# A change to a kernel

A Trainium2 kernel in raw Bass. Each change is traced through the code before it is run; then its result is given, and at the end why.

## The kernel

This version passes the check below. Parts that the changes do not touch are left out, as marked.

~~~python
from contextlib import ExitStack
import concourse.bass as bass
from concourse import mybir
ALU = mybir.AluOpType
ACT = mybir.ActivationFunctionType
AX_X = mybir.AxisListType.X
F32 = mybir.dt.float32
F32R = mybir.dt.float32r
U32 = mybir.dt.uint32
P = 128
D = 256
KD = D // P
NQ = 256
QT = NQ // P
NCTX = 4096
CT = NCTX // P
NT = CT + QT
H = 16
DH = 64
INNER = H * DH
NPASS = H // 2
NU = NT // 2
STEPS = NPASS * NU
# ... lines 24 to 42 left out
        self.c, self.per, self.i, self.ring = c, per, i, ring or per
# ... lines 44 to 90 left out
def perceiver_kernel(nc, a, out):
    with ExitStack() as outer:
        def sem(name):
            return outer.enter_context(nc.semaphore(name))
        def keep(name, shape, dt=F32):
            return outer.enter_context(nc.sbuf_tensor(name, shape, dt))
        x_res = keep("x_res", [P, QT, D])
        ident = keep("ident", [P, P])
        ones = keep("ones", [P, P])
# ... lines 100 to 102 left out
        with ExitStack() as inner:
            def hold(name, shape, dt=F32):
                return inner.enter_context(nc.sbuf_tensor(name, shape, dt))
# ... lines 106 to 108 left out
            tile_mask = hold("tile_mask", [P, NT])
            minus_bound = hold("minus_bound", [P, 1])
            xn = hold("xn", [P, NT, KD, 2, P], F32R)
            prepare(nc, sem, a, x_res, ident, ones, neg_half, w_raw[0], w_pair[0], q_parts, tile_mask, minus_bound, xn)
            attention(nc, sem, a, x_res, ident, ones, neg_half, w_raw, w_pair, q_parts, tile_mask, minus_bound, xn, fw, ew)
        with ExitStack() as scope:
            ew.rest(lambda name, shape, dt=F32: scope.enter_context(nc.sbuf_tensor(name, shape, dt)))
            performer(nc, sem, a, x_res, ident, neg_half, fw, ew)
            experts(nc, sem, a, x_res, ident, neg_half, ew)
        store_result(nc, sem, out, x_res)
def prepare(nc, sem, a, x_res, ident, ones, neg_half, w_raw, w_pair, q_parts, tile_mask, minus_bound, xn):
    groups = NG + 1
    ctx_rows = a["ctx_1024"].rearrange("o (g j p) d -> g p (o j) d", p=P, j=GT)
    with ExitStack() as ctx:
        def sb(name, shape, dt=F32):
            return ctx.enter_context(nc.sbuf_tensor("p_" + name, shape, dt))
        def ring(n, name, shape, dt=F32):
            return [sb(f"{name}{b}", shape, dt) for b in range(n)]
# ... lines 127 to 167 left out
        block = ctx.enter_context(nc.Block())
        @block.sync
        def _(sp):
            sp.dma_start(x_res[:], a["x"].rearrange("o (j p) d -> p (o j) d", p=P)).then_inc(x_in, 16)
            sp.dma_start(rows[1][:], ctx_rows[0]).then_inc(rows_in[1], 16)
            sp.dma_start(rows[2][:], ctx_rows[1]).then_inc(rows_in[2], 16)
            sp.dma_start(rows[0][:], ctx_rows[2]).then_inc(rows_in[0], 16)
            for n in range(groups):
                if n >= 1 and n + 3 < groups:
                    sp.wait_ge(z_done, n + 1)
                    sp.dma_start(rows[n % 3][:], ctx_rows[n + 2]).then_inc(rows_in[n % 3], 16)
        @block.gpsimd
        def _(pool):
            nc.gpsimd.memset(ident[:], 0.0).then_inc(ident_zeroed, 1)
            nc.gpsimd.memset(neg_half[:], -0.5).then_inc(const_done, 1)
            nc.gpsimd.memset(ones[:], 1.0).then_inc(const_done, 1)
            pool.wait_ge(ident_zeroed, 1)
            nc.gpsimd.affine_select(out=ident[:], in_=ident[:], compare_op=ALU.not_equal, fill=1.0,
# ... lines 186 to 193 left out
            def weights_lo():
                pool.wait_ge(w_hi, 1)
                nc.gpsimd.tensor_tensor(w_pair[:, :, 1, :], w_raw[:], w_pair[:, :, 0, :].bitcast(F32),
                                        ALU.subtract).then_inc(w_lo, 1)
# ... lines 198 to 203 left out
            nc.gpsimd.tensor_tensor(wq[:, :, 1, :], wq_raw, wq[:, :, 0, :].bitcast(F32), ALU.subtract).then_inc(wq_lo, 1)
# ... lines 205 to 214 left out
        def _(act):
            act.dma_start(wq_raw, a["L0_xattn_Wq"].rearrange("(k p) n -> p k n", p=P)).then_inc(wq_in, 16)
            with nc.allow_non_contiguous_dma(reason="a vector onto partitions"):
                for n, name in enumerate(("ln_l_g", "ln_l_b", "ln_x_g", "ln_x_b")):
                    act.dma_start(gains[:, n // 2, n % 2, :], a["L0_xattn_" + name].rearrange("(k p) -> p k", p=P)).then_inc(gains_in, 16)
                for n, name in enumerate(("qn_g", "kn_g")):
                    act.dma_start(gq[:, n, :], a["L0_xattn_" + name].partition_broadcast(P)).then_inc(gq_in, 16)
                    for c in range(2):
                        act.dma_start(gq_col[c * DH:(c + 1) * DH, n:n + 1], a["L0_xattn_" + name].rearrange("(p o) -> p o", o=1)).then_inc(gq_in, 16)
# ... lines 224 to 226 left out
            def affine_and_hi(n):
# ... lines 228 to 231 left out
                for k in range(KD):
                    last = nc.scalar.activation(u[n % 2][:, k, 0:t].rearrange("p t n -> p (t n)"), zt_ps[n % 2][:, k, 0:t * P],
                                                ACT.Identity, scale=gains[:, which, 0, k:k + 1], bias=gains[:, which, 1, k:k + 1])
                last.then_inc(u_done, 1)
                act.wait_ge(u_done, n + 1)
                for k in range(KD):
                    last = nc.scalar.activation(parts_of(n)[:, 0:t, k, 0, :], u[n % 2][:, k, 0:t], ACT.Copy)
                last.then_inc(hi_done, 1)
            def squares(j):
# ... lines 241 to 243 left out
                nc.scalar.activation(q_sq.rearrange("p h d -> p (h d)"), q_ps[:, j, :], ACT.Square,
                                     scale=DH ** -0.5).then_inc(q_sq_done, 1)
            def weights_hi():
                act.wait_ge(w_in, 32)
                nc.scalar.activation(w_pair[:, :, 0, :], w_raw[:], ACT.Copy).then_inc(w_hi, 1)
            def keep_qt(c):
                act.wait_ge(qt_done, c + 1)
                nc.scalar.activation(q_parts[:, 2 * c:2 * c + 2, 0, :], qt_of(c), ACT.Copy, scale=gqk_col[:]).then_inc(qt_hi, 1)
            act.wait_ge(wq_in, 16)
            nc.scalar.activation(wq[:, :, 0, :], wq_raw, ACT.Copy).then_inc(wq_hi, 1)
# ... lines 254 to 256 left out
            weights_hi()
# ... lines 258 to 271 left out
        def _(dve):
# ... lines 273 to 288 left out
            def normalise(n, src):
                b = n % 2
                dve.wait_ge(root_done, n + 1)
                if n >= 2:
                    dve.wait_ge(zt_done, n - 1)
                for j in range(tiles_of(n)):
                    last = nc.vector.tensor_scalar(z[b][:, j, :], src[:, j, :], mean_var[b][:, j, 0:1],
                                                   rstd[b][:, j:j + 1], ALU.subtract, ALU.mult)
                last.then_inc(z_done, 1)
            def lo(n):
                b, t = n % 2, tiles_of(n)
                dve.wait_ge(hi_done, n + 1)
                for k in range(KD):
                    last = nc.vector.tensor_tensor(parts_of(n)[:, 0:t, k, 1, :], u[b][:, k, 0:t], parts_of(n)[:, 0:t, k, 0, :].bitcast(F32), ALU.subtract)
# ... lines 303 to 311 left out
            def scale_queries(j):
                dve.wait_ge(q_rms_done, j + 1)
                nc.vector.tensor_tensor(qn[:, j, :, :], q_ps[:, j, :].rearrange("p (h d) -> p h d", d=DH),
                                        q_rms[:, j, :].unsqueeze(2).to_broadcast([P, H, DH]), ALU.mult).then_inc(qn_done, 1)
            def qt_lo_part(c):
                dve.wait_ge(qt_hi, c + 1)
                nc.vector.scalar_tensor_tensor(q_parts[:, 2 * c:2 * c + 2, 1, :], qt_of(c),
                                               gqk_col[:], q_parts[:, 2 * c:2 * c + 2, 0, :].bitcast(F32),
                                               ALU.mult, ALU.subtract).then_inc(qt_lo, 1)
            dve.wait_ge(x_in, 16)
            for j in range(QT):
                link(nc.vector.bn_stats(first_stats[:, j, :], x_res[:, j, :]))
# ... lines 324 to 326 left out
            for j in range(QT):
                link(nc.vector.tensor_scalar(z[1][:, j, :], x_res[:, j, :], first_mv[:, j, 0:1],
                                             first_rstd[:, j:j + 1], ALU.subtract, ALU.mult))
            statistics(0, z[1])
            statistics(1, arrived(1))
            normalise(0, z[1])
            link(nc.vector.memset(tile_mask[:, 0:QT], 1.0))
            normalise(1, rows[1])
            statistics(2, arrived(2))
            normalise(2, rows[2])
# ... lines 337 to 339 left out
            normalise(3, rows[0])
            dve.wait_ge(gq_in, 16 * 6)
            nc.vector.scalar_tensor_tensor(gqk_col[:], gq_col[:, 0:1], DH ** -0.5, gq_col[:, 1:2], ALU.mult, ALU.mult).then_inc(col_done, 1)
            link(nc.vector.scalar_tensor_tensor(gqk[:], gq[:, 0, :], DH ** -0.5, gq[:, 1, :], ALU.mult, ALU.mult))
            statistics(4, arrived(4))
            link(nc.vector.scalar_tensor_tensor(bound[:, 0:DH], gqk[:], -1.0, gqk[:], ALU.mult, ALU.max))
            lo(2)
            mean_squares(0)
            normalise(4, rows[1])
# ... lines 349 to 351 left out
            normalise(5, rows[2])
            link(nc.vector.reduce_max(bound[:, DH:DH + 1], bound[:, 0:DH], AX_X))
# ... lines 354 to 356 left out
            normalise(6, rows[0])
            link(nc.vector.tensor_scalar(bound[:, DH + 1:DH + 2], bound[:, DH:DH + 1], float(DH), -EXP_ROOM, ALU.mult, ALU.add))
            statistics(7, arrived(7))
            link(nc.vector.tensor_scalar(minus_bound[:], bound[:, DH + 1:DH + 2], 0.0, -1.0, ALU.max, ALU.mult))
            scale_queries(1)
            lo(5)
            normalise(7, rows[1])
            dve.wait_ge(mask_in, 16)
            link(nc.vector.tensor_copy(tile_mask[:, QT:NT], mask_raw[:]))
            statistics(8, arrived(8))
            lo(6)
            normalise(8, rows[2])
# ... lines 369 to 375 left out
        def _(pe):
            def transposes(n):
# ... lines 378 to 380 left out
                for k in range(KD):
                    for j in range(tiles_of(n)):
                        last = nc.tensor.transpose(zt_ps[n % 2][:, k, j * P:(j + 1) * P],
                                                   z[n % 2][:, j, k * P:(k + 1) * P], ident[:])
# ... lines 385 to 391 left out
            for j in range(QT):
                for c in range(INNER // 512):
                    last = part_products(nc, q_ps[:, j, c * 512:(c + 1) * 512],
                                         lambda k, s: xn[:, j, k, s, :],
                                         lambda k, s: wq[:, k, s, c * 512:(c + 1) * 512])
                last.then_inc(q_done, 1)
                transposes(3 + j)
            for n in range(5, 8):
                transposes(n)
            def transpose_queries(c):
                for g in range(2 * c, 2 * c + 2):
                    for j in range(QT):
                        last = nc.tensor.transpose(qt_of(c)[:, g % 2, j * P:(j + 1) * P],
                                                   qn[:, j, 2 * g:2 * g + 2].rearrange("p c d -> p (c d)"), ident[:])
                last.then_inc(qt_done, 1)
            pe.wait_ge(qn_done, QT)
            transpose_queries(0)
            transpose_queries(1)
            transposes(8)
            transpose_queries(2)
            transpose_queries(3)
def part_products(nc, out, stationary, moving, kd=KD):
    terms = [(k, s, m) for k in range(kd) for s, m in ((0, 0), (0, 1), (1, 0))]
    for n, (k, s, m) in enumerate(terms):
# ... lines 416 to 422 stand in the diff
        k_sq = ring(2, "k_sq", [P, 2, 2, DH])
        k_ss = ring(2, "k_ss", [P, 2, 2])
        k_rms = ring(2, "k_rms", [P, 2, 2])
# ... lines 426 to 452 stand in the diff
                for s in range(2):
                    sp.dma_start(w_raw[g % 2][:, :, s * P:(s + 1) * P], wkv_view(a)[g, s]).then_inc(w_in[g % 2], 16)
            def load_wout(g):
                sp.dma_start(wout[g % 2][:], a["L0_xattn_Wout"][g * P:(g + 1) * P, :]).then_inc(wout_in[g % 2], 16)
            sp.dma_start(bout[:], a["L0_xattn_bout"].partition_broadcast(P)).then_inc(bout_in, 16)
            load_weights(1)
            load_wout(0)
            load_wout(1)
            for name, tile in fw.w.items():
                sp.dma_start(tile[:], a["L0_attn_" + name].rearrange("(k p) n -> p k n", p=P)).then_inc(fw.w_in, 16)
            with nc.allow_non_contiguous_dma(reason="a vector onto partitions"):
                for name, tile in fw.columns.items():
                    sp.dma_start(tile[:], a["L0_attn_" + name].rearrange("(k p) -> p k", p=P)).then_inc(fw.bias_in, 16)
            for name, tile in fw.spread.items():
                sp.dma_start(tile[:], a["L0_attn_" + name].partition_broadcast(P)).then_inc(fw.bias_in, 16)
            sp.dma_start(ew.w1_raw[0][:], a["ffn_W1"][0].rearrange("(k p) f -> p k f", p=P)).then_inc(ew.w1_in[0], 16)
            sp.dma_start(ew.w2_raw[0][:], a["ffn_W2"][0].rearrange("(t p) n -> p t n", p=P)).then_inc(ew.w2_in[0], 16)
            sp.dma_start(ew.b1[:], a["ffn_b1"]).then_inc(ew.b1_in, 16)
            sp.wait_ge(fw.blocks_zeroed, 1)
            for h in range(H // KD):
                sp.dma_start(fw.proj_bd[DHP * h:DHP * (h + 1), h, :], a["L0_attn_proj"]).then_inc(fw.proj_in, 16)
            for g in range(2, NPASS):
# ... lines 475 to 481 stand in the diff
            def project(n):
                g, b = n // NU, n % 2
                if n % NU == 0 and g:
                    pe.wait_ge(w_lo, g)
                if n >= 2:
                    pe.wait_ge(kn_done, n - 1)
                    pe.wait_ge(v_kept, n - 1)
                for i in range(2):
                    last = part_products(nc, kv_ps[b][:, i, :], lambda k, s: xn[:, 2 * (n % NU) + i, k, s, :],
                                         lambda k, s: w_pair[g % 2][:, k, s, :])
# ... lines 492 to 565 stand in the diff
                act.wait_ge(kv_done, n + 1)
                if n >= 2:
                    act.wait_ge(ss_done, n - 1)
                nc.scalar.activation(k_sq[n % 2][:].rearrange("p i c d -> p i (c d)"), kv_ps[n % 2][:, :, 0:P], ACT.Square,
                                     scale=DH ** -0.5).then_inc(sq_done, 1)
            def keep_v(n):
                if n >= V_RING:
                    act.wait_ge(pv_done, n - V_RING + 1)
                for i in range(2):
                    t = 2 * (n % NU) + i
                    last = nc.scalar.activation(v[n % V_RING][:, i].rearrange("p c d -> p (c d)"), kv_ps[n % 2][:, i, P:2 * P],
                                                ACT.Copy, scale=tile_mask[:, t:t + 1])
                last.then_inc(v_kept, 1)
            def keep_kt(n):
# ... lines 580 to 615 stand in the diff
                dve.wait_ge(rms_done, n + 1)
                dve.wait_ge(v_kept, n + 1)
                if n >= 2:
                    dve.wait_ge(kt_done, n - 1)
                nc.vector.scalar_tensor_tensor(kn[n % 2][:], k_rms[n % 2][:].unsqueeze(3).to_broadcast([P, 2, 2, DH]), 1.0 / RMS_FLOOR,
                                               kv_ps[n % 2][:, :, 0:P].rearrange("p i (c d) -> p i c d", d=DH),
# ... lines 622 to 641 stand in the diff
                    dve.wait_ge(rms_done, n - 1)
# ... lines 643 to 687 stand in the diff
                pool.wait_ge(ss_done, n + 1)
                if n >= 2:
                    pool.wait_ge(kn_done, n - 1)
                nc.gpsimd.tensor_tensor(k_rms[n % 2][:].rearrange("p i c -> p (i c)"), k_ss[n % 2][:].rearrange("p i c -> p (i c)"),
                                        neg_half[:, 0:4], ALU.pow).then_inc(rms_done, 1)
            def weights_lo(g):
                pool.wait_ge(w_hi, g)
                nc.gpsimd.tensor_tensor(w_pair[g % 2][:, :, 1, :], w_raw[g % 2][:], w_pair[g % 2][:, :, 0, :].bitcast(F32),
                                        ALU.subtract).then_inc(w_lo, 1)
            nc.gpsimd.memset(fw.proj_bd[:], 0.0).then_inc(fw.blocks_zeroed, 1)
            nc.gpsimd.memset(fw.diag_bd[:], 0.5 * DHP ** -0.5).then_inc(fw.blocks_started, 1)
            nc.gpsimd.memset(fw.pair_mask[:], 1.0).then_inc(fw.blocks_started, 1)
            for n in range(STEPS):
                root(n)
                g, u = (n - 2) // NU, (n - 2) % NU
                if 0 <= g < NPASS - 1 and u == 7:
                    weights_lo(g + 1)
                if n == 20:
                    pool.wait_ge(fw.blocks_started, 2)
                    for k, (tile, pattern, rows) in enumerate(((fw.diag_bd, [[-DHP, H // KD]], DHP), (fw.pair_mask, [[-M, 2], [0, VW]], M))):
                        nc.gpsimd.affine_select(out=tile[:], in_=tile[:], compare_op=ALU.is_ge, fill=0.0, base=0,
                                                pattern=pattern, channel_multiplier=1).then_inc(fw.blocks_half, 1)
                        pool.wait_ge(fw.blocks_half, 1 + k)
                        nc.gpsimd.affine_select(out=tile[:], in_=tile[:], compare_op=ALU.is_ge, fill=0.0, base=rows - 1,
                                                pattern=[[-s, c] for s, c in pattern], channel_multiplier=-1).then_inc(fw.blocks_done, 1)
def row_norm(nc, dve, own, eps_done, root_done, src, dst, stats, mean_var, var_eps, rstd):
    for j in range(QT):
        last = nc.vector.bn_stats(stats[:, j, :], src[:, j, :])
# ... lines 716 to 718 left out
        last = nc.vector.bn_aggr(mean_var[:, j, :], stats[:, j, :])
# ... lines 720 to 723 left out
    for j in range(QT):
        last = nc.vector.tensor_scalar(dst[:, j, :], src[:, j, :], mean_var[:, j, 0:1], rstd[:, j:j + 1],
                                       ALU.subtract, ALU.mult)
    return last
def performer(nc, sem, a, x_res, ident, neg_half, fw, ew):
    HH = H // KD
    with ExitStack() as ctx:
        def sb(name, shape, dt=F32):
            return ctx.enter_context(nc.sbuf_tensor("f_" + name, shape, dt))
        w, columns, spread = fw.w, fw.columns, fw.spread
        stats, mean_var, var_eps, rstd = sb("stats", [P, QT, 6]), sb("mean_var", [P, QT, 2]), sb("var_eps", [P, QT]), sb("rstd", [P, QT])
        z, zt = sb("z", [P, QT, D]), sb("zt", [P, KD, NQ])
        proj_bd, diag_bd, pair_mask = fw.proj_bd, fw.diag_bd, fw.pair_mask
        qk_t = sb("qk_t", [P, 2, KD, 2, NQ], F32R)
        proj_p = sb("proj_p", [P, 2, HH * M], F32R)
        qk_sq = sb("qk_sq", [P, 2, KD, NQ])
# ... lines 740 to 745 left out
        qp_t = sb("qp_t", [PAIR, NPAIR * NQ])
        inverse = sb("inverse", [P, QT, H])
        o, o_t, h_t = sb("o", [P, QT, H, DHP]), sb("o_t", [P, KD, NQ]), sb("h_t", [P, KD, NQ])
        y = sb("y", [P, QT, D])
        ps = ctx.enter_context(nc.psum_tensor("f_ps", [P, 8, 512], F32))
# ... lines 751 to 755 left out
        less_done, exp_done, feats_done = sem("f_less_done"), sem("f_exp_done"), sem("f_feats_done")
# ... lines 757 to 760 left out
        block = ctx.enter_context(nc.Block())
        @block.sync
        def _(sp):
            sp.dma_start(ew.w1_raw[1][:], a["ffn_W1"][1].rearrange("(k p) f -> p k f", p=P)).then_inc(ew.w1_in[1], 16)
            sp.dma_start(ew.w2_raw[1][:], a["ffn_W2"][1].rearrange("(t p) n -> p t n", p=P)).then_inc(ew.w2_in[1], 16)
        @block.gpsimd
        def _(pool):
# ... lines 768 to 772 left out
            nc.gpsimd.tensor_tensor(ew.w1_first[:, :, 1, :], ew.w1_raw[0][:], ew.w1_first[:, :, 0, :].bitcast(F32),
                                    ALU.subtract).then_inc(ew.w1_lo, 1)
        @block.tensor
        def _(pe):
            pe.wait_ge(z_done, 1)
            for k in range(KD):
                for j in range(QT):
                    last = nc.tensor.transpose(ps[:, k, j * P:(j + 1) * P], z[:, j, k * P:(k + 1) * P], ident[:])
# ... lines 781 to 783 left out
            def transposed(n, name):
                for half in range(KD):
                    for k in range(KD):
                        last = nc.tensor.matmul(ps[:, 4 + 2 * n + half, 0:NQ], w[name][:, k, half * P:(half + 1) * P],
# ... lines 788 to 790 left out
            for j in range(QT):
                for k in range(KD):
                    last = nc.tensor.matmul(ps[:, 2 + j, 0:D], zt[:, k, j * P:(j + 1) * P], w["Wv"][:, k, :],
# ... lines 794 to 799 left out
            for n in range(2):
                pe.wait_ge(qk_lo, (n + 1) * KD)
                for j in range(QT):
                    for half in range(KD):
                        bank = ps[:, 4 * n + 2 * j + half]
                        part_products(nc, bank[:, 0:HH * M], lambda k, s: qk_t[:, n, half, s, j * P:(j + 1) * P],
                                      lambda k, s: proj_p[:, s, :], 1)
                        last = nc.tensor.matmul(bank[:, HH * M:HH * M + HH], qk_sq[:, n, half, j * P:(j + 1) * P],
# ... lines 808 to 810 left out
            for g in range(NPAIR):
                for j in range(QT):
                    at = g * NQ + j * P
                    last = nc.tensor.transpose(ps[0:PAIR, at // 512, at % 512:at % 512 + P],
                                               feats[:, 0, j, g * PAIR:(g + 1) * PAIR], ident[:])
# ... lines 816 to 825 left out
            for j in range(QT):
                for g in range(NPAIR):
                    last = nc.tensor.matmul(ps[:, 6 + j, g * 2 * VW:(g + 1) * 2 * VW], qp_t[:, g * NQ + j * P:g * NQ + (j + 1) * P],
# ... lines 829 to 831 left out
            for k in range(KD):
                for j in range(QT):
                    last = nc.tensor.transpose(ps[:, k, j * P:(j + 1) * P],
                                               o[:, j].rearrange("p h d -> p (h d)")[:, k * P:(k + 1) * P], ident[:])
            last.then_inc(ot_done, 1)
            pe.wait_ge(ot_kept, 1)
            for half in range(KD):
                for k in range(KD):
                    last = nc.tensor.matmul(ps[:, 2 + half, 0:NQ], w["Wo"][:, k, half * P:(half + 1) * P], o_t[:, k, :],
# ... lines 841 to 843 left out
            for j in range(QT):
                for k in range(KD):
                    last = nc.tensor.matmul(ps[:, 4 + j, 0:D], h_t[:, k, j * P:(j + 1) * P], w["Wfc"][:, k, :],
# ... lines 847 to 849 left out
        def _(act):
            act.wait_ge(ew.w1_in[0], 16)
            nc.scalar.activation(ew.w1_first[:, :, 0, :], ew.w1_raw[0][:], ACT.Copy).then_inc(ew.w1_hi, 1)
            act.wait_ge(ew.w2_in[0], 16)
            nc.scalar.activation(ew.w2_first[:, :, 0, :], ew.w2_raw[0][:], ACT.Copy).then_inc(ew.w2_hi, 1)
            act.wait_ge(fw.bias_in, 16 * 5)
            for n, name in enumerate(("bq", "bk")):
                for half in range(KD):
                    act.wait_ge(qk_done, n * KD + half + 1)
                    nc.scalar.activation(qk_t[:, n, half, 0, :], ps[:, 4 + 2 * n + half, 0:NQ], ACT.Identity,
                                         bias=columns[name][:, half:half + 1])
                    nc.scalar.activation(qk_sq[:, n, half, :], ps[:, 4 + 2 * n + half, 0:NQ], ACT.Square,
                                         bias=columns[name][:, half:half + 1]).then_inc(qk_kept, 1)
            for n in range(2):
                side = feats[:, n].rearrange("p j m -> p (j m)")
                act.wait_ge(less_done, n + 1)
                nc.scalar.activation(side, side, ACT.Exp).then_inc(exp_done, 1)
            act.wait_ge(qp_done, 1)
            nc.scalar.activation(qp_t[:], ps[0:PAIR, 0:4].rearrange("p b n -> p (b n)"), ACT.Copy).then_inc(qp_kept, 1)
            act.wait_ge(ht_done, 1)
            for half in range(KD):
                last = nc.scalar.activation(h_t[:, half, :], ps[:, 2 + half, 0:NQ], ACT.Identity,
                                            bias=columns["bo"][:, half:half + 1])
            last.then_inc(ht_kept, 1)
        @block.vector
        def _(dve):
            row_norm(nc, dve, own, eps_done, root_done, x_res, z, stats, mean_var, var_eps, rstd).then_inc(z_done, 1)
# ... lines 877 to 882 left out
            nc.vector.tensor_copy(zt[:], ps[:, 0:KD, 0:NQ]).then_inc(zt_kept, 1)
# ... lines 884 to 887 left out
            nc.vector.tensor_tensor(proj_p[:, 1, :], flat, proj_p[:, 0, :].bitcast(F32), ALU.subtract).then_inc(proj_scaled, 1)
            link(nc.vector.memset(v_one[:], 1.0))
            dve.wait_ge(fw.bias_in, 16 * 5)
            def lo_parts(n, name):
                for half in range(KD):
                    dve.wait_ge(qk_kept, n * KD + half + 1)
                    nc.vector.scalar_tensor_tensor(qk_t[:, n, half, 1, :], ps[:, 4 + 2 * n + half, 0:NQ], columns[name][:, half:half + 1],
                                                   qk_t[:, n, half, 0, :].bitcast(F32), ALU.add, ALU.subtract).then_inc(qk_lo, 1)
            lo_parts(0, "bq")
            dve.wait_ge(v_done, 1)
            for j in range(QT):
                last = nc.vector.tensor_tensor(v_one[:, j, :, 0:DHP], ps[:, 2 + j, 0:D].rearrange("p (h d) -> p h d", d=DHP),
                                               spread["bv"][:].rearrange("p (h d) -> p h d", d=DHP), ALU.add)
# ... lines 901 to 907 left out
            def subtract(n, most):
                link(nc.vector.tensor_tensor(less[:, n], ps[:, 4 * n:4 * n + 4, HH * M:HH * M + HH], most, ALU.add))
                nc.vector.tensor_tensor(feats[:, n].rearrange("p j (k h m) -> p (j k) h m", k=KD, m=M), exponents(n),
                                        less[:, n].unsqueeze(3).to_broadcast([P, QT * KD, HH, M]), ALU.subtract).then_inc(less_done, 1)
            def finish(n):
                dve.wait_ge(exp_done, n + 1)
                nc.vector.tensor_scalar(feats[:, n], feats[:, n], FEAT_EPS, M ** -0.5, ALU.add, ALU.mult).then_inc(feats_done, 1)
            link(highest(0))
            subtract(0, top[:, 0])
# ... lines 917 to 923 left out
            subtract(1, top[:, 1])
            finish(1)
            dve.wait_ge(ew.w2_hi, 1)
            nc.vector.tensor_tensor(ew.w2_first[:, :, 1, :], ew.w2_raw[0][:], ew.w2_first[:, :, 0, :].bitcast(F32),
                                    ALU.subtract).then_inc(ew.w2_lo, 1)
            dve.wait_ge(fw.blocks_done, 2)
            dve.wait_ge(context_done, 1)
            nc.vector.tensor_tensor(kv_ctx[:], ps[0:PAIR, 4, 0:NPAIR * 2 * VW].rearrange("p (g n) -> p g n", g=NPAIR),
                                    pair_mask[:].rearrange("p c n -> p (c n)").unsqueeze(1).to_broadcast([PAIR, NPAIR, 2 * VW]),
                                    ALU.mult).then_inc(context_kept, 1)
            dve.wait_ge(o_ready, 1)
            sums = ps[:, 6:8, 0:H * VW].rearrange("p j (h d) -> p j h d", d=VW)
            link(nc.vector.reciprocal(inverse[:], sums[:, :, :, DHP]))
            for j in range(QT):
                last = nc.vector.tensor_tensor(o[:, j], sums[:, j, :, 0:DHP], inverse[:, j].unsqueeze(2).to_broadcast([P, H, DHP]), ALU.mult)
            last.then_inc(o_kept, 1)
            dve.wait_ge(ot_done, 1)
            nc.vector.tensor_copy(o_t[:], ps[:, 0:KD, 0:NQ]).then_inc(ot_kept, 1)
            dve.wait_ge(fc_done, 1)
            link(nc.vector.tensor_tensor(y[:], ps[:, 4:6, 0:D], spread["bfc"][:].unsqueeze(1).to_broadcast([P, QT, D]), ALU.add))
            for j in range(QT):
                last = nc.vector.scalar_tensor_tensor(x_res[:, j, :], y[:, j, :], 0.0, x_res[:, j, :], ALU.max, ALU.add)
            link(last)
def experts(nc, sem, a, x_res, ident, neg_half, ew):
# ... lines 948 to 951 left out
    with ExitStack() as ctx:
        def sb(name, shape, dt=F32):
            return ctx.enter_context(nc.sbuf_tensor("e_" + name, shape, dt))
# ... lines 955 to 993 left out
        def _(sp):
            sp.dma_start(wg[:], a["L0_ffn_Wg"].rearrange("(k p) e -> p k e", p=P)).then_inc(wg_in, 16)
            sp.dma_start(b2[:], a["ffn_b2"]).then_inc(b2_in, 16)
            def load(t):
                e = bass.ds(t.n, 1)
                sp.wait_ge(w1_lo, t.n - 1)
                sp.dma_start(w1_raw[t.slot][:], a["ffn_W1"][e].rearrange("e (k p) f -> p (e k) f", p=P)).then_inc(w1_in[t.slot], 16)
                sp.wait_ge(w2_lo, t.n - 1)
                sp.dma_start(w2_raw[t.slot][:], a["ffn_W2"][e].rearrange("e (t p) n -> p (e t) n", p=P)).then_inc(w2_in[t.slot], 16)
            run(sp, load, 2, E1, 2)
        @block.gpsimd
        def _(pool):
# ... lines 1006 to 1008 left out
            def lo1(t):
                pool.wait_ge(w1_hi, t.n + 1)
                nc.gpsimd.tensor_tensor(w1[t.slot][:, :, 1, :], w1_raw[t.slot][:], w1[t.slot][:, :, 0, :].bitcast(F32),
                                        ALU.subtract).then_inc(w1_lo, 1)
# ... lines 1013 to 1019 left out
        def _(pe):
# ... lines 1021 to 1042 left out
            def down(t):
# ... lines 1044 to 1047 left out
                for half in range(2):
                    pe.wait_ge(act_lo, t.n * 2 + (1 + half))
# ... lines 1050 to 1074 left out
        def _(act):
            def hi1(t):
# ... lines 1077 to 1079 left out
                nc.scalar.activation(w1[t.slot][:, :, 0, :], w1_raw[t.slot][:], ACT.Copy).then_inc(w1_hi, 1)
            def hi2(t):
# ... lines 1082 to 1084 left out
                nc.scalar.activation(w2[t.slot][:, :, 0, :], w2_raw[t.slot][:], ACT.Copy).then_inc(w2_hi, 1)
# ... lines 1086 to 1100 left out
            nc.scalar.activation(zp[:, :, 0, :], zt[:], ACT.Copy).then_inc(zp_hi, 1)
            act.wait_ge(neg_done, 1)
            for j in range(QT):
                last = nc.scalar.activation(gate_exp[:, j, :], gate_ps[:, j * E:(j + 1) * E], ACT.Exp,
                                            bias=neg_top[:, j:j + 1], accum_out=gate_sum[:, j:j + 1])
# ... lines 1106 to 1111 left out
        def _(dve):
            row_norm(nc, dve, own, eps_done, root_done, x_res, z, stats, mean_var, var_eps, rstd).then_inc(z_done, 1)
# ... lines 1114 to 1118 left out
            def lo2(t):
                dve.wait_ge(w2_hi, t.n + 1)
                nc.vector.tensor_tensor(w2[t.slot][:, :, 1, :], w2_raw[t.slot][:], w2[t.slot][:, :, 0, :].bitcast(F32), ALU.subtract).then_inc(w2_lo, 1)
            def split_act(t):
                for half in range(2):
                    tiles = slice(half * FH, (half + 1) * FH)
                    dve.wait_ge(silu_done, t.n * BANKS + (half + 1) * (BANKS // 2))
                    if t.c >= 1:
                        dve.wait_ge(down_done, t.n * 2 + (half - 1))
                    nc.vector.tensor_copy(act_p[:, 0, tiles], act_f[:, tiles]).then_inc(act_hi, 1)
                    dve.wait_ge(act_hi, t.n * 2 + (1 + half))
                    nc.vector.tensor_tensor(act_p[:, 1, tiles], act_f[:, tiles], act_p[:, 0, tiles].bitcast(F32), ALU.subtract).then_inc(act_lo, 1)
            def add(t):
# ... lines 1132 to 1146 left out
            nc.vector.tensor_tensor(zp[:, :, 1, :], zt[:], zp[:, :, 0, :].bitcast(F32), ALU.subtract).then_inc(zp_done, 1)
# ... lines 1148 to 1181 left out
def store_result(nc, sem, out, x_res):
    with ExitStack() as ctx:
# ... lines 1184 to 1186 left out
        def _(sp):
            sp.dma_start(out.rearrange("o (j p) d -> p (o j) d", p=P), x_res[:]).then_inc(stored, 16)
            sp.wait_ge(stored, 16)
# ... lines 1190 to 1211 left out
~~~

## The check

Each version is built for the chip and then run in the instruction-level simulator with its race detector on. The run must end, and the outputs must be finite and agree with the reference within bounds. A version can fail by a data race, a semaphore race, a deadlock, NaN or inf, wrong values, a read of memory that it has not written, or a refusal by the build. The simulator fills memory that was never written with NaN and refuses most reads of bytes that still belong to an earlier tile. The race detector takes semaphore waits and drains, with what follows from them, as order. Queue order serves between TensorE's matmuls and transposes, except in the row-tile case below; on another engine it does not order a compute instruction's write after an earlier compute instruction's read, whatever the distance. It also counts as data races, when nothing orders them, two engines on one PSUM bank and 32-partition quadrant, reads included; two matmuls from different row tiles of one tiling mode into one bank and quadrant; and two Pool instructions in which different Q7 cores both read or both write the same 16 partitions, the cores being counted from each operand's start partition. A wait on an engine's compute instruction covers its earlier compute instructions. Most reads of SBUF or PSUM bytes last written under another tensor's name are refused, padding included.

## Change 1, to the kernel above

~~~diff
--- before.py
+++ after.py
@@ -416,7 +416,8 @@
         last = nc.tensor.matmul(out, stationary(k, s), moving(k, m), start=n == 0, stop=n == len(terms) - 1)
     return last
 def attention(nc, sem, a, x_res, ident, ones, neg_half, w_raw, w_pair, q_parts, tile_mask, minus_bound, xn, fw, ew):
-    V_RING = 4
+    V_RING = 6
+    P_RING = 4
     with ExitStack() as ctx:
         def ring(n, name, shape, dt=F32):
             return [ctx.enter_context(nc.sbuf_tensor(f"{name}{b}", shape, dt)) for b in range(n)]
@@ -426,27 +427,30 @@
         kn = ring(2, "kn", [P, 2, 2, DH])
         kt = ring(2, "kt", [P, 2, 2 * P], F32R)
         v = ring(V_RING, "v", [P, 2, 2, DH])
-        probs = ring(2, "probs", [P, 2, 2, NQ])
-        probs_sum = ring(1, "probs_sum", [P, 2, NQ])[0]
+        probs = ring(P_RING, "probs", [P, 2, 2, NQ])
+        probs_sum = ring(2, "probs_sum", [P, 2, NQ])
         heads_out = ring(1, "heads_out", [P, NQ])[0]
-        inverse = ring(1, "inverse", [P, 2, QT])[0]
+        inverse = ring(1, "inverse", [P, NQ])[0]
         wout = ring(2, "wout", [P, D])
         bout = ring(1, "bout", [P, D])[0]
         kv_ps = [ctx.enter_context(nc.psum_tensor(f"kv_ps{b}", [P, 2, 2 * P], F32)) for b in range(2)]
-        kt_ps = ctx.enter_context(nc.psum_tensor("kt_ps", [P, 512], F32))
-        s_ps = [ctx.enter_context(nc.psum_tensor(f"s_ps{c}", [P, 2, NQ], F32)) for c in range(2)]
-        o_ps = [ctx.enter_context(nc.psum_tensor(f"o_ps{b}", [P, 512], F32)) for b in range(2)]
-        sum_ps = ctx.enter_context(nc.psum_tensor("sum_ps", [P, 2, NQ], F32))
+        s_ps = [[ctx.enter_context(nc.psum_tensor(f"s_ps{h}{c}", [P, 2, NQ], F32)) for c in range(2)] for h in range(2)]
+        o_ps = [ctx.enter_context(nc.psum_tensor(f"o_ps{b}", [P, 2, NQ], F32)) for b in range(2)]
         w_in, w_hi, w_lo = [sem(f"w_next_in{b}") for b in range(2)], sem("w_next_hi"), sem("w_next_lo")
         wout_in, bout_in, bout_added = [sem(f"wout_in{b}") for b in range(2)], sem("bout_in"), sem("bout_added")
         kv_done, sq_done, ss_done, rms_done = sem("kv_done"), sem("sq_done"), sem("ss_done"), sem("rms_done")
         v_kept, kn_done, kt_done, kt_hi, kt_lo = sem("v_kept"), sem("kn_done"), sem("kt_done"), sem("kt_hi"), sem("kt_lo")
         s_done, exp_done, sum_done, pv_done = sem("s_done"), sem("exp_done"), sem("sum_done"), sem("pv_done")
-        out_kept, totals_done, inverse_done, y_done, y_added = (
-            sem("out_kept"), sem("totals_done"), sem("inverse_done"), sem("y_done"), sem("y_added"))
+        totals_done, inverse_done, out_kept, y_done, y_added = (
+            sem("totals_done"), sem("inverse_done"), sem("out_kept"), sem("y_done"), sem("y_added"))
         block = ctx.enter_context(nc.Block())
         def exists(n):
             return 0 <= n < STEPS
+        def kt_ps(n):
+            return s_ps[0][n % 2][:].rearrange("p i q -> p (i q)")[:, 0:2 * P]
+        def ended(m):
+            g = (2 * m + 2) // NU - 1
+            return g if 0 <= g < NPASS and ((g + 1) * NU - 1) // 2 == m else None
         @block.sync
         def _(sp):
             def load_weights(g):
@@ -475,7 +479,7 @@
                 if g >= 3:
                     sp.wait_ge(w_lo, g - 2)
                 load_weights(g)
-                sp.wait_ge(y_done, 2 * (g - 1))
+                sp.wait_ge(y_done, g - 1)
                 load_wout(g)
         @block.tensor
         def _(pe):
@@ -492,74 +496,67 @@
                 last.then_inc(kv_done, 1)
             def transpose_k(n):
                 pe.wait_ge(kn_done, n + 1)
-                if n:
-                    pe.wait_ge(kt_lo, n)
+                if n >= 2:
+                    pe.wait_ge(exp_done, 2 * (n - n % 2 - 2) + 1 + n % 2)
                 for i in range(2):
-                    last = nc.tensor.transpose(kt_ps[:, i * P:(i + 1) * P], kn[n % 2][:, i].rearrange("p c d -> p (c d)"), ident[:])
+                    last = nc.tensor.transpose(kt_ps(n)[:, i * P:(i + 1) * P], kn[n % 2][:, i].rearrange("p c d -> p (c d)"), ident[:])
                 last.then_inc(kt_done, 1)
             def scores(n):
                 g, b = n // NU, n % 2
-                pe.wait_ge(kt_lo, n + 1)
-                if n:
-                    pe.wait_ge(exp_done, 2 * n)
+                pe.wait_ge(kt_lo, n - n % 2 + 2)
+                if n >= 2:
+                    pe.wait_ge(exp_done, 2 * (n - 1))
                 for i in range(2):
                     for t, (s, m) in enumerate(((0, 0), (0, 1), (1, 0))):
                         for c in range(2):
                             half = slice(c * DH, (c + 1) * DH)
-                            last = nc.tensor.matmul(s_ps[c][:, i, :], kt[b][half, s, i * P:(i + 1) * P],
+                            last = nc.tensor.matmul(s_ps[b][c][:, i, :], kt[b][half, s, i * P:(i + 1) * P],
                                                     q_parts[half, g, m, :], start=t == 0, stop=t == 2)
                             if i == 1 and t == 2:
                                 last.then_inc(s_done, 1)
             def weight_v(n):
                 g, u = n // NU, n % NU
                 if u == 0 and g >= 2:
-                    pe.wait_ge(y_added, 2 * (g - 1))
+                    pe.wait_ge(y_added, g - 1)
                 pe.wait_ge(exp_done, 2 * n + 2)
                 for i in range(2):
                     for c in range(2):
-                        last = nc.tensor.matmul(o_ps[g % 2][c * DH:(c + 1) * DH, 0:NQ], v[n % V_RING][:, i, c, :],
-                                                probs[n % 2][:, i, c, :], start=u == 0 and i == 0,
+                        last = nc.tensor.matmul(o_ps[g % 2][c * DH:(c + 1) * DH, 0, :], v[n % V_RING][:, i, c, :],
+                                                probs[n % P_RING][:, i, c, :], start=u == 0 and i == 0,
                                                 stop=u == NU - 1 and i == 1, skip_group_check=True)
                 last.then_inc(pv_done, 1)
             def totals(g):
-                pe.wait_ge(out_kept, g + 1)
                 pe.wait_ge(sum_done, 2 * (g + 1) * NU)
                 for c in range(2):
-                    for j in range(QT):
-                        last = nc.tensor.matmul(o_ps[g % 2][:, c * QT + j:c * QT + j + 1], probs_sum[:, c, j * P:(j + 1) * P],
-                                                ones[:, 0:1], start=True, stop=True)
+                    last = nc.tensor.matmul(o_ps[g % 2][c * DH:(c + 1) * DH, 1, :], ones[:, 0:DH], probs_sum[g % 2][:, c, :],
+                                            start=True, stop=True)
                 last.then_inc(totals_done, 1)
-            def project_out(g, c):
-                if c == 0:
-                    pe.wait_ge(wout_in[g % 2], 16 * (g // 2 + 1))
-                    pe.wait_ge(inverse_done, g + 1)
-                else:
-                    pe.wait_ge(y_added, 2 * g + 1)
-                half = slice(c * DH, (c + 1) * DH)
+            def project_out(g):
+                pe.wait_ge(wout_in[g % 2], 16 * (g // 2 + 1))
+                pe.wait_ge(out_kept, g + 1)
                 for j in range(QT):
-                    last = nc.tensor.matmul(o_ps[g % 2][:, j * D:(j + 1) * D], heads_out[half, j * P:(j + 1) * P],
-                                            wout[g % 2][half, :], start=True, stop=True)
+                    last = nc.tensor.matmul(o_ps[g % 2][:, j, :], heads_out[:, j * P:(j + 1) * P], wout[g % 2][:], start=True, stop=True)
                 last.then_inc(y_done, 1)
-            for n in range(-2, STEPS + 1):
-                if exists(n + 2):
-                    project(n + 2)
-                if exists(n + 1):
-                    transpose_k(n + 1)
-                if exists(n):
-                    scores(n)
-                if exists(n - 1):
-                    weight_v(n - 1)
-                g, u = n // NU - 1, n % NU
-                if 0 <= g < NPASS - 1:
-                    if u == 2:
-                        totals(g)
-                    if u == 3:
-                        project_out(g, 0)
-                    if u == 5:
-                        project_out(g, 1)
+            for m in range(-1, STEPS // 2 + 1):
+                a = 2 * m
+                for n in (a, a + 1):
+                    if exists(n):
+                        transpose_k(n)
+                for n in (a + 2, a + 3):
+                    if exists(n):
+                        project(n)
+                if ended(m - 3) is not None:
+                    project_out(ended(m - 3))
+                for n in (a, a + 1):
+                    if exists(n):
+                        scores(n)
+                for n in (a - 2, a - 1):
+                    if exists(n):
+                        weight_v(n)
+                if ended(m - 2) is not None:
+                    totals(ended(m - 2))
             totals(NPASS - 1)
-            project_out(NPASS - 1, 0)
-            project_out(NPASS - 1, 1)
+            project_out(NPASS - 1)
         @block.scalar
         def _(act):
             def square(n):
@@ -580,36 +577,32 @@
                 act.wait_ge(kt_done, n + 1)
                 if n >= 2:
                     act.wait_ge(s_done, 2 * (n - 1))
-                nc.scalar.activation(kt[n % 2][:, 0, :], kt_ps[:, 0:2 * P], ACT.Copy).then_inc(kt_hi, 1)
+                nc.scalar.activation(kt[n % 2][:, 0, :], kt_ps(n), ACT.Copy).then_inc(kt_hi, 1)
             def weights(n):
-                if n >= 2:
-                    act.wait_ge(pv_done, n - 1)
-                    act.wait_ge(sum_done, 2 * (n - 1))
+                if n >= P_RING:
+                    act.wait_ge(pv_done, n - P_RING + 1)
+                    act.wait_ge(sum_done, 2 * (n - P_RING + 1))
                 for c in range(2):
                     act.wait_ge(s_done, 2 * n + 1 + c)
-                    nc.scalar.activation(probs[n % 2][:, :, c, :], s_ps[c][:], ACT.Exp, bias=minus_bound[:]).then_inc(exp_done, 1)
-            def keep_out(g):
-                act.wait_ge(pv_done, (g + 1) * NU)
-                if g:
-                    act.wait_ge(y_done, 2 * g)
-                nc.scalar.activation(heads_out[:], o_ps[g % 2][:, 0:NQ], ACT.Copy).then_inc(out_kept, 1)
+                    nc.scalar.activation(probs[n % P_RING][:, :, c, :], s_ps[n % 2][c][:], ACT.Exp, bias=minus_bound[:]).then_inc(exp_done, 1)
             def weights_hi(g):
                 act.wait_ge(w_in[g % 2], 32 * ((g + 1) // 2))
                 nc.scalar.activation(w_pair[g % 2][:, :, 0, :], w_raw[g % 2][:], ACT.Copy).then_inc(w_hi, 1)
-            for n in range(-2, STEPS):
-                if exists(n + 2):
-                    square(n + 2)
-                    keep_v(n + 2)
-                if exists(n + 1):
-                    keep_kt(n + 1)
-                if exists(n):
-                    weights(n)
-                g, u = n // NU, n % NU
-                if g >= 1 and u == 1:
-                    keep_out(g - 1)
-                if 0 <= g < NPASS - 1 and u == 6:
-                    weights_hi(g + 1)
-            keep_out(NPASS - 1)
+            for m in range(-1, STEPS // 2):
+                a = 2 * m
+                for n in (a, a + 1):
+                    if exists(n):
+                        keep_kt(n)
+                for n in (a + 2, a + 3):
+                    if exists(n):
+                        square(n)
+                        keep_v(n)
+                for n in (a, a + 1):
+                    if exists(n):
+                        weights(n)
+                for n in (a, a + 1):
+                    if 0 <= n // NU < NPASS - 1 and n % NU == 6:
+                        weights_hi(n // NU + 1)
         @block.vector
         def _(dve):
             def scale_k(n):
@@ -622,20 +615,17 @@
                                                ALU.min, ALU.mult).then_inc(kn_done, 1)
             def add_weights(n):
                 g, u = n // NU, n % NU
+                dve.wait_ge(exp_done, 2 * n + 2)
                 for i in range(2):
-                    if i == 0:
-                        dve.wait_ge(exp_done, 2 * n + 2)
                     if n or i:
                         dve.wait_ge(sum_done, 2 * n + i)
-                    seen = tile_mask[:, 2 * u + i:2 * u + i + 1]
+                    seen, total = tile_mask[:, 2 * u + i:2 * u + i + 1], probs_sum[g % 2][:]
                     if u == 0 and i == 0:
-                        nc.vector.tensor_scalar(sum_ps[:], probs[n % 2][:, i], seen, None, ALU.mult).then_inc(sum_done, 1)
+                        if g >= 2:
+                            dve.wait_ge(totals_done, g - 1)
+                        nc.vector.tensor_scalar(total, probs[n % P_RING][:, i], seen, None, ALU.mult).then_inc(sum_done, 1)
                     else:
-                        total = probs_sum if u == NU - 1 and i == 1 else sum_ps
-                        if total is probs_sum and g:
-                            dve.wait_ge(totals_done, g)
-                        nc.vector.scalar_tensor_tensor(total[:], probs[n % 2][:, i], seen, sum_ps[:],
-                                                       ALU.mult, ALU.add).then_inc(sum_done, 1)
+                        nc.vector.scalar_tensor_tensor(total, probs[n % P_RING][:, i], seen, total, ALU.mult, ALU.add).then_inc(sum_done, 1)
             def mean_square(n):
                 dve.wait_ge(sq_done, n + 1)
                 if n >= 2:
@@ -643,45 +633,47 @@
                 nc.vector.reduce_sum(k_ss[n % 2][:], k_sq[n % 2][:], AX_X).then_inc(ss_done, 1)
             def kt_rest(n):
                 dve.wait_ge(kt_hi, n + 1)
-                nc.vector.tensor_tensor(kt[n % 2][:, 1, :], kt_ps[:, 0:2 * P], kt[n % 2][:, 0, :].bitcast(F32), ALU.subtract).then_inc(kt_lo, 1)
-            def invert(g):
+                nc.vector.tensor_tensor(kt[n % 2][:, 1, :], kt_ps(n), kt[n % 2][:, 0, :].bitcast(F32), ALU.subtract).then_inc(kt_lo, 1)
+            def normalise(g):
                 dve.wait_ge(totals_done, g + 1)
                 if g:
-                    dve.wait_ge(y_added, 2 * g)
-                nc.vector.reciprocal(inverse[:].rearrange("p c j -> p (c j)"), o_ps[g % 2][:, 0:2 * QT]).then_inc(inverse_done, 1)
-            def add_out(g, c):
-                dve.wait_ge(y_done, 2 * g + c + 1)
+                    dve.wait_ge(out_kept, g)
+                nc.vector.reciprocal(inverse[:], o_ps[g % 2][:, 1, :]).then_inc(inverse_done, 1)
                 dve.wait_ge(inverse_done, g + 1)
-                if g or c:
-                    dve.wait_ge(y_added, 2 * g + c)
-                for j in range(QT):
-                    last = nc.vector.scalar_tensor_tensor(x_res[:, j, :], o_ps[g % 2][:, j * D:(j + 1) * D], inverse[:, c, j:j + 1],
-                                                          x_res[:, j, :], ALU.mult, ALU.add)
-                last.then_inc(y_added, 1)
-            for n in range(-2, STEPS + 1):
-                if exists(n + 1):
-                    scale_k(n + 1)
-                if exists(n - 1):
-                    add_weights(n - 1)
-                if exists(n + 2):
-                    mean_square(n + 2)
-                if exists(n + 1):
-                    kt_rest(n + 1)
-                if n == 3:
+                if g:
+                    dve.wait_ge(y_done, g)
+                nc.vector.tensor_tensor(heads_out[:], o_ps[g % 2][:, 0, :], inverse[:], ALU.mult).then_inc(out_kept, 1)
+            def add_out(g):
+                dve.wait_ge(y_done, g + 1)
+                if g:
+                    dve.wait_ge(y_added, g)
+                nc.vector.tensor_tensor(x_res[:], x_res[:], o_ps[g % 2][:], ALU.add).then_inc(y_added, 1)
+            for m in range(-1, STEPS // 2 + 1):
+                a = 2 * m
+                for n in (a, a + 1):
+                    if exists(n):
+                        kt_rest(n)
+                if exists(a - 2):
+                    add_weights(a - 2)
+                for n in (a + 2, a + 3):
+                    if exists(n):
+                        mean_square(n)
+                if exists(a + 2):
+                    scale_k(a + 2)
+                if exists(a - 1):
+                    add_weights(a - 1)
+                if exists(a + 3):
+                    scale_k(a + 3)
+                if m == 2:
                     dve.wait_ge(bout_in, 16)
                     nc.vector.tensor_tensor(x_res[:], x_res[:], bout[:].unsqueeze(1).to_broadcast([P, QT, D]), ALU.add).then_inc(bout_added, 1)
                     dve.wait_ge(bout_added, 1)
-                g, u = n // NU - 1, n % NU
-                if 0 <= g < NPASS - 1:
-                    if u == 3:
-                        invert(g)
-                    if u == 4:
-                        add_out(g, 0)
-                    if u == 6:
-                        add_out(g, 1)
-            invert(NPASS - 1)
-            add_out(NPASS - 1, 0)
-            add_out(NPASS - 1, 1)
+                if ended(m - 3) is not None:
+                    normalise(ended(m - 3))
+                if ended(m - 4) is not None:
+                    add_out(ended(m - 4))
+            normalise(NPASS - 1)
+            add_out(NPASS - 1)
         @block.gpsimd
         def _(pool):
             def root(n):
~~~

### Trace

1. The hunks in order, with D=256, NQ=256, QT=2, NU=17, NPASS=8, STEPS=136.
   - V_RING goes from 4 to 6 and P_RING=4 is new.
   - `probs` has 4 slots and `probs_sum` 2. `inverse` is now [P, NQ]. `sum_ps` and the `kt_ps` tensor go, `s_ps[h][c]` takes four banks, and `o_ps` is [P, 2, NQ].
   - Helpers `kt_ps(n)` and `ended(m)` are added.
   - SP's `y_done` threshold becomes g-1.
   - PE runs steps in pairs, transposes K into `s_ps[0][n % 2]`, puts totals into `o_ps[..][:, 1, :]`, and has one `project_out`.
   - ACT loses `keep_out` and runs in pairs.
   - DVE accumulates in SBUF and gains `normalise`. `add_out` is now one instruction.

2. Banks and space. Each `kv_ps`, `s_ps` and `o_ps` tensor is 2*256*4 = 2048 B, one bank: 2 + 4 + 2 = 8, which is all that PSUM has. SBUF grows by 2 KiB (v), 8 KiB (probs), 2 KiB (probs_sum) and about 1 KiB (inverse), 13 KiB in all. The attention scope comes to about 39 KiB. The shapes in `fw` and `ew` are left out, so a full total cannot be formed. `prepare` sits under the same residents with 12 KiB of rows plus z, u, qn and the wq buffers. The growth looks small beside that.

3. `a = 2 * m` reuses the name of the inputs. It is local to the tensor, scalar and vector functions, and none of their printed bodies reads `a["..."]`. SP reads the inputs in its own function. This closes.

4. Can K's transposes hit scores that are still being read? `transpose_k(n)` waits `exp_done >= 2 * (n - n % 2 - 2) + 1 + n % 2`.
   - For n=2 that is 1: `weights(0)`, c=0, has read `s_ps[0][0]`.
   - For n=3 it is 2: `weights(0)`, c=1, has read `s_ps[0][1]`.
   - For n=134 it is 265, step 132 c=0.
   The earlier `kt_ps` readers are covered because `scores(n-2)` waited on `kt_lo`, and `kt_rest` itself waits on `kt_hi`.

5. Can `scores` overwrite K's transposes before they are used? Scores 0 writes `s_ps[0][0]` and `s_ps[0][1]`, which hold the transposes of 0 and 1. Its wait is `kt_lo >= 0 - 0 + 2 = 2`, so both are read. Scores 1 writes `s_ps[1][*]`. Scores 3 waits exp_done 4, so `weights(1)` is finished. The two row tiles c=0 and c=1 keep separate banks. Each start flag comes after the other i's group in that bank has stopped. The transposes fill columns 0:256, which is exactly what `keep_kt` reads.

6. Are the `s_done` values ambiguous now that two scores steps run back to back? The increments come from one engine as 2n+1 and 2n+2. The Trainium skill's TensorE page says matmuls start and finish in program order, so a threshold names one instruction. This closes.

7. Rings.
   - `keep_v(6)` waits pv_done 1, that is `weight_v(0)`, the previous user of slot 0.
   - `weights(4)` waits pv_done 1 and sum_done 2, so both readers of probs slot 0 are done.
   - `kt`: `keep_kt(2)` waits s_done 2.
   - `k_sq`, `k_ss`, `k_rms` and `kn` keep their waits.
   - `project(n)` keeps kn_done and v_kept at n-1. `scale_k` waits for `v_kept`, so ACT and DVE do not meet on a kv bank.

8. `ended`. Pass 0 ends at n=16, pair 8: 18//17-1=0 and 16//2=8, so 0 is returned. Pair 7 gives 16//17-1=-1, None. Pass 1 ends at n=33, pair 16: 34//17-1=1. Pass 7 ends at pair 67. The loops stop at m=68, so `ended(m-2)` reaches 66 and pass 7 is handled only by the closing calls. No pass is done twice or missed.

9. Sums. The first add of pass g>=2 waits `totals_done >= g-1`, which is totals(g-2), the last reader of that `probs_sum` slot. Each in-place add waits `sum_done >= 2n+i`, which orders it against DVE's own previous add. `totals(0)` runs at m=10 and waits sum_done 34. Those sums come from pair 8, added by DVE at m=9. Step 17, in the same pair, goes to `probs_sum[1]` and `o_ps[1]`.

10. Does the totals start flag harm the outputs beside it in the bank? The PSUM page says `first_mm` clears bits over the bank and written quadrants and leaves the data. The pass's 17 accumulating steps have stopped by then. Columns 256:512 get the totals, and slot 0 keeps its sums. The two c halves write quadrants 0-1 and 2-3. `ones[:, 0:DH]` by `probs_sum[:, c, :]` gives 64 identical rows of the head's denominator, matching the partitions of that head's output.

11. `normalise(g)` waits totals_done, out_kept g (old `inverse` read), inverse_done g+1 and y_done g (old `heads_out` read). Its multiply has one PSUM and one SBUF input, which is legal. `project_out` then contracts 128 partitions, both heads together, after `out_kept`. It overwrites both halves only after they are read. `add_out` has matching [P,2,256] shapes, waits y_done g+1 and orders on y_added g. `weight_v` at the start of pass g waits `y_added >= g-1`, add_out(g-2), on the same bank. The bias add at m=2 precedes the first add_out at m=12.

12. Deadlock candidate: PE at m=11 runs `project_out(0)` before scores 22, while DVE runs `normalise(0)` at the end of its own m=11. DVE first needs kt_hi for 22 and 23, exp_done 44 from weights 21, and squares, roots and v_kept for 24 and 25. Transposes 22-23 and projects 24-25 come before `project_out` on PE, and ACT does keep_kt, square and keep_v before weights 22. totals(0) was at m=10. Nothing there needs scores 22, so no cycle forms.

13. Pool. In pass g it waits w_hi g+1 after root(gNU+9). ACT's `weights_hi` sits in the pair that holds gNU+6, whose scores need roots only up to a+3 <= gNU+9. That closes even when combined with step 12. SP: load_wout(2) waits y_done 1, load_wout(7) waits 6, and the last wait on `wout_in[1]` is 64 after loads 1, 3, 5 and 7. The next W loads follow well before their `weights_hi`: load 3 after m=11, use at n=40.

14. Weighing. No fault was found. The riskiest new access is K's transposes sharing the scores banks, closed by `pe.wait_ge(kt_lo, n - n % 2 + 2)` and the exp_done wait in `transpose_k`. The remaining doubt is SBUF space, since some shapes are hidden. The forecast is a pass.

Verdict before the run: it passes the check (chance of passing: 88 in 100).

### Result

The version passed the check. It also gave the right result on a Trainium2 chip.

## Why change 1 passed

A near version deadlocked:

~~~text
DeadlockException: Deadlock detected!
simulate(): machine quiescent with 7 timeline(s) still parked — deadlock:
  Core 0: PE waits for DVE, DVE waits for PE.
  The program has branches, so an instruction said to be still to come may never run.
  Core 0: PE is stuck at I-2656 (EventSemaphore, just before kernel.py:524): y_added (Sem180) is 1 and must be >= 2. DVE I-8611 (TensorTensor, kernel.py:650) would add 1, but comes 57 instructions after I-8512, where DVE is stuck; 3 more instructions would add to it.
[cut]
~~~

From that version to this one:

~~~diff
--- before.py
+++ after.py
@@ -450,5 +450,5 @@
             return s_ps[0][n % 2][:].rearrange("p i q -> p (i q)")[:, 0:2 * P]
         def ended(m):
-            g = (2 * m + 1) // NU - 1
+            g = (2 * m + 2) // NU - 1
             return g if 0 <= g < NPASS and ((g + 1) * NU - 1) // 2 == m else None
         @block.sync
~~~

The riskiest place is the handing over of a finished pass. PE and DVE now walk steps in pairs, but NU = 17 is odd, so passes end alternately on the first and second step of a pair. `g = (2 * m + 2) // NU - 1` handles both: pair 8 gives 18//17-1 = 0, and pair 16 gives 34//17-1 = 1. Thus `totals(1)` runs at m=18, `project_out(1)` and `normalise(1)` at m=19, and `add_out(1)` at m=20. `weight_v(51)` at m=26, which opens pass 3 and waits `y_added >= 2`, is served.

The near version had `2 * m + 1`. Pair 16 then gives 33//17-1 = 0, whose last pair is 8, so `ended(16)` is None. Passes 1, 3 and 5 are never closed in the loop. The message fits: PE is stuck with `y_added` at 1, needing 2, which is `weight_v(51)`. DVE's awaited semaphore is not printed; likely it is `totals_done >= 2` in `add_weights(51)`, also m=26. Only `totals(0)` has run, and PE would reach `totals(2)` at m=27, behind its own wait.

The rule comes from the code, and the message confirms it: every pass must be closed exactly once, since the waits count passes. The chip result was right for this version; the near version on a chip is not run.

The trace in hindsight. Step 8 decided it: "Pass 1 ends at n=33, pair 16: 34//17-1=1" is the very case where the near version fails, and the pass that ends on an even step was tested beside it. Step 11 supplies the wait that depends on it, `y_added >= g-1`. Step 14 names the shared scores banks as the riskiest access, whereas the near run shows the pass-end formula was just as fragile. Step 2 rested on left-out `fw`, `ew` and `prepare` shapes; the pass settles that everything fits.

To carry over. When a loop over single steps becomes a loop over pairs and a pass has an odd number of steps, evaluate the pass-end formula for one pass ending on each half of a pair, and check that each count that later waits need is reached.
